# A change to a kernel

A Trainium2 kernel in raw Bass. Each change is traced through the code before it is run; then its result is given, and at the end why.

## The inputs

From the reference program:

~~~python
kernel_name = 'mk_adaln_d1_jaxref_r8_a5ae19'
~~~

The reference program's inputs, by name, type and shape:

~~~text
L0_attn_x: float32 [2, 1024, 128]
L0_attn_in_proj_f: float32 [512, 128]
L0_attn_conv_w_f: float32 [256, 4]
L0_attn_conv_b_f: float32 [256]
L0_attn_x_proj_f: float32 [96, 256]
L0_attn_dt_w_f: float32 [256, 64]
L0_attn_dt_b_f: float32 [256]
L0_attn_A_log_f: float32 [256, 16]
L0_attn_D_f: float32 [256]
L0_attn_out_proj_f: float32 [128, 256]
L0_attn_in_proj_b: float32 [512, 128]
L0_attn_conv_w_b: float32 [256, 4]
L0_attn_conv_b_b: float32 [256]
L0_attn_x_proj_b: float32 [96, 256]
L0_attn_dt_w_b: float32 [256, 64]
L0_attn_dt_b_b: float32 [256]
L0_attn_A_log_b: float32 [256, 16]
L0_attn_D_b: float32 [256]
L0_attn_out_proj_b: float32 [128, 256]
L0_attn_ln_w: float32 [128]
L0_attn_ln_b: float32 [128]
L0_ffn_Wg: float32 [8, 128]
L0_ffn_W1: float32 [8, 128, 512]
L0_ffn_b1: float32 [8, 512]
L0_ffn_W2: float32 [8, 512, 128]
L0_ffn_b2: float32 [8, 128]
L0_c: float32 [2, 128]
L0_wmod: float32 [128, 768]
~~~

## The kernel

This version passes the check below. Parts that the changes do not touch are left out, as marked.

~~~python
import numpy as np
import concourse.bass as bass
from concourse import mybir
from contextlib import ExitStack
NB, L, D = 2, 1024, 128
DI, DS, DC, DR = 256, 16, 4, 64
E, TOPK, F = 8, 64, 512
P = 128
NH = DI // P
NBLK = L // P
CH = 512
NCH = L // CH
BPC = CH // P
XD = DR + 2 * DS
NU = 2 * NB
NG = NU * DS
NT = NG * NH
PAD = DC - 1
FC = F // P
NPAIR = E // 2
EPS = 1e-5
NBIAS = 2 * NH
WPARTS = [("a_log", 2 * NH * DS), ("dskip", 2 * NH),
          ("in_x", 2 * DI), ("in_z", 2 * DI), ("xproj", 2 * NH * XD), ("outproj", 2 * NH * D),
          ("wg", E), ("b1", E * FC), ("b2", E), ("bias", 2 * NBIAS), ("convc", 2 * NH * DC)]
WAT, WCOLS = {}, 0
# ... lines 27 to 29 left out
CONVW_COLS = 2 * DC * DI
FIRST_ITEMS = ([("B", 0), ("B", 1), ("BT", 0)]
               + [("DT", j) for j in range(4)] + [("DV", 0), ("DV", 1), ("DU", 2), ("DU", 3)])
LAST_ITEMS = [("YT", j) for j in range(4)] + [("O", j) for j in range(2)]
NORM_ITEMS = [("LT", 0), ("LT", 1), ("LG", 0), ("ST", 0), ("QT", 0), ("QE", 0), ("CT", 0), ("PS", 0)]
NORM_AT = {9: 0, 10: 1, 24: 5, 25: 6}
SCALE_AT, GAIN_AT, ADD_AT, LNX_AT = 12, 14, 16, 31
POW_AT = (10, 25)
NORM_ITEM_AT = {("LT", 0): 1, ("LT", 1): 2, ("LG", 0): 4, ("ST", 0): 8, ("QT", 0): 16, ("QE", 0): 17, ("CT", 0): 25,
                ("PS", 0): 27}
SOFTMAX_AT = 7
LAST_GATES_AT = 11
QUARTERS_AT, EXPERTS_AT, CUT_AT = 10, 19, 24
NQ = 4
QL = L // NQ
NR = TOPK // 8
NPICK = 2 * NR - 1
def parts_of(kind):
    return 4 if kind == "X" else 1 if kind in ("QT", "QE", "CT") else 2
# ... lines 49 to 87 left out
PARTS, ENDS, SP_AT = schedule()
DIRECT = [DS * u + s for u, s in [(1, 4), (2, 4)]]
SCALED = [g for g in range(NG) if g not in DIRECT]
ORDER = [(k, j, 0) for k, j in FIRST_ITEMS]
ORDER += [it for it in ENDS if it is not None]
NLAST = len(ORDER)
ORDER += [(k, j, NU - 1) for k, j in LAST_ITEMS] + [(k, j, 1) for k, j in NORM_ITEMS]
NUMBER = {it: n for n, it in enumerate(ORDER)}
NFIRST = len(FIRST_ITEMS)
BY_ACT = ("B", "DT", "DU", "YT", "LT")
BY_DVE = ("DV", "X", "Z", "BT", "O", "LG", "ST", "QT", "QE", "CT", "PS")
def count_of(it, kinds):
    return sum(o[0] in kinds for o in ORDER[:NUMBER[it] + 1])
def directs(e):
    return sum(NH * g < e for g in DIRECT) * NH - (e // NH in DIRECT and e % NH == 1)
def dbu_count(e, i):
    return NCH * (e - directs(e)) + i + 1
def da_count(e, i):
    return e + directs(e) + i + 1
def product_at(e):
    u, t = divmod(e, DS * NH)
    if u + 1 == NU or t - SP_AT[u] not in (1, 2):
        return None
    return t - SP_AT[u] - 1
def build_block(nc, x_d, mod_d, wpack_d, bcast_d, dtw_d, w1_d, w2_d, crow_d, out_d):
    fp32 = mybir.dt.float32
    ALU = mybir.AluOpType
    ACT = mybir.ActivationFunctionType
    AX = mybir.AxisListType
    ctx = ExitStack()
    with ctx:
        def sb(name, shape):
            return ctx.enter_context(nc.sbuf_tensor(name, shape, fp32))
        def pb(name, shape):
            return ctx.enter_context(nc.psum_tensor(name, shape, fp32))
        def sem(name):
            return ctx.enter_context(nc.semaphore(name))
# ... lines 125 to 128 left out
        bias3 = ctx.enter_context(nc.sbuf_tensor("bias3", [3, 2, NH, P], mybir.dt.bfloat16))
        ones3 = ctx.enter_context(nc.sbuf_tensor("ones3", [3, 1], mybir.dt.bfloat16))
        part16 = ctx.enter_context(nc.sbuf_tensor("part16", [P, 2, NBIAS], mybir.dt.bfloat16))
# ... lines 132 to 156 left out
        ident = sb("ident", [P, P])
# ... lines 158 to 168 left out
        upto = ctx.enter_context(nc.sbuf_tensor("upto", [P, P], mybir.dt.bfloat16))
        ones16 = ctx.enter_context(nc.sbuf_tensor("ones16", [P, P], mybir.dt.bfloat16))
        marks = ctx.enter_context(nc.sbuf_tensor("marks", [P, NBLK, 2, E], mybir.dt.bfloat16))
        yT = pb("yT", [P, NH, NBLK, P])
        dBu = [pb(f"dBu{i}", [P, CH]) for i in range(3)]
        pro = pb("pro", [P, CH])
        def bank(it):
            n = NUMBER[it]
            if n >= NLAST:
                return [pro, dBu[1]][(n - NLAST) % 2]
            if n < NFIRST:
                return [pro, yT[:, 0, 0:BPC], yT[:, 0, BPC:NBLK], yT[:, 1, 0:BPC], yT[:, 1, BPC:NBLK]][n % 5]
            return pro
        def flat(b):
            return b[:, :] if len(b.shape) == 2 else b.rearrange("p n t -> p (n t)")
        def wait_x(eng, half, c, u):
            if u == 0:
                eng.wait_ge(x0_ready, half + 1)
            else:
                wait_item(eng, "X", half * NCH + c, u)
# ... lines 189 to 268 left out
        scattered = sem("scattered")
        x2_ready = sem("x2_ready")
# ... lines 271 to 273 left out
        def w(name, n=None):
            return wp[:, WAT[name]:WAT[name] + (dict(WPARTS)[name] if n is None else n)]
        def down_bank(q):
            return dBu[0] if q % 2 == 0 else dBu[2]
        def up_bank(q):
            return flat(yT[:, 0, q % 2 * BPC:(q % 2 + 1) * BPC])
        def dtb(dr, half):
            at = WAT["bias"] + NBIAS + dr * NH + half
            return wp[:, at:at + 1]
        def unit(u):
            return u // 2, u % 2, u % 2
        def wait_item(eng, *it):
            if it[0] in BY_ACT:
                eng.wait_ge(item_act, count_of(it, BY_ACT))
            else:
                eng.wait_ge(item_dve, count_of(it, BY_DVE))
        def chunks(u):
            return range(NCH) if u % 2 == 0 else range(NCH - 1, -1, -1)
        def wait_delta(eng, half, u):
            if u == 0:
                wait_item(eng, "DT", half * NCH + NCH - 1, 0)
            else:
                eng.wait_ge(delta_ready, NH * (u - 1) + half + 1)
        def xh(half):
            return yT[:, half].rearrange("p n t -> p (n t)")
# ... lines 299 to 301 left out
        outproj = w("outproj").rearrange("p (d h c) -> p d h c", d=2, h=NH)
# ... lines 303 to 353 left out
        def _(sp):
            def load_x(b):
                sp.dma_start(x[:, b], x_d[b].rearrange("(n p) d -> p n d", p=P)).then_inc(s_x[b], 16)
# ... lines 357 to 364 left out
            for g in range(NG):
# ... lines 366 to 372 left out
                if g == NG - DS // 2:
                    wait_item(sp, "X", 3, NU - 1)
                    sp.wait_ge(var_ready, 2)
                    wait_item(sp, "LG", 0, 0)
# ... lines 377 to 393 left out
        def _(g_):
            g_.memset(ident[:, :], 0.0).then_inc(s_c, 1)
            g_.memset(ones[:, :], 1.0).then_inc(s_c, 1)
            g_.memset(mhalf[:, :], -0.5).then_inc(s_c, 1)
# ... lines 398 to 416 left out
            def pool_du(half, u):
                _, _, par = unit(u)
                wait_delta(g_, half, u)
                for c in range(NCH):
                    wait_item(g_, "X", half * NCH + c, u)
                g_.tensor_tensor(du[:, half, :], delta[par][:, half, :], xc[par][:, half, :],
                                 ALU.mult).then_inc(du_ready, 1)
            def direct_product(e):
                k, half = DIRECT.index(e // NH), e % NH
                g_.wait_ge(bb_ready, 16 * (k + 1))
                g_.wait_ge(du_ready, NH * (e // (DS * NH)) + half + 1)
                g_.wait_ge(scan_done, NCH * (e - 2))
                g_.tensor_tensor(dA[:, e % 3, :], du[:, half, :], Bb[:, :], ALU.mult).then_inc(direct_ready, 1)
# ... lines 430 to 443 left out
            def first_gain():
                g_.wait_ge(first_scaled, 1)
                g_.tensor_tensor(acc[:, 0], acc[:, 0], g1[:, 0:1, :].to_broadcast([P, NBLK, D]), ALU.mult).then_inc(gained, 1)
            def first_add():
                g_.wait_ge(gained, 1)
                g_.tensor_tensor(x[:, 0], x[:, 0], acc[:, 0], ALU.add).then_inc(first_added, 1)
# ... lines 450 to 478 left out
        def _(act):
            cnt = [0]
            def then_wait(ins):
                cnt[0] += 1
                ins.then_inc(act_step, 1)
                act.wait_ge(act_step, cnt[0])
# ... lines 485 to 491 left out
            def modulate(b):
                act.wait_ge(xn_turned, b + 1)
                for c in range(NCH):
                    src = yT[:, 0, c * BPC:(c + 1) * BPC].rearrange("p n t -> p (n t)") if b == 0 else dBu[1 + c][:, :]
                    last = nc.scalar.activation(hT[:, b, PAD + c * CH:PAD + (c + 1) * CH], src, ACT.Identity,
                                                bias=modT[:, 0, b:b + 1], scale=modT[:, 1, b:b + 1])
                last.then_inc(ht_ready, 1)
            modulate(0)
            def item_a(kind, j, u):
# ... lines 501 to 519 left out
                elif kind == "DU":
                    nc.scalar.activation(duT[par][:, c * BPC:(c + 1) * BPC, half * P:(half + 1) * P],
                                         src.rearrange("p (n d) -> p n d", n=BPC), ACT.Copy).then_inc(item_act, 1)
                elif kind == "LT":
                    nc.scalar.activation(lnT[:, u, j * CH:(j + 1) * CH], src, ACT.Identity, bias=modT[:, 3, u:u + 1],
# ... lines 525 to 527 left out
            def softplus(u):
                _, _, par = unit(u)
                wait_item(act, "DT", NH * NCH - 1, u)
                for half in range(NH):
                    nc.scalar.activation(delta[par][:, half, :], pre[:, half, :], ACT.Softplus).then_inc(delta_ready, 1)
            def exp_tile(e):
                u, s, half = e // (DS * NH), e // NH % DS, e % NH
                _, dr, par = unit(u)
                if s == 0:
                    wait_delta(act, half, u)
                if e >= 3:
                    act.wait_ge(scan_done, NCH * (e - 2))
                nc.scalar.activation(dA[:, e % 3, :], delta[par][:, half, :], ACT.Exp,
                                     scale=Aneg[:, dr, half, s:s + 1]).then_inc(da_ready, 1)
            def exp_chunk(e, i):
                u, s, half = e // (DS * NH), e // NH % DS, e % NH
                _, dr, par = unit(u)
                q, c = NCH * e + i, chunks(u)[i]
                act.wait_ge(scan_done, q - 2)
                nc.scalar.activation(dBu[q % 3][:, :], delta[par][:, half, c * CH:(c + 1) * CH], ACT.Exp,
                                     scale=Aneg[:, dr, half, s:s + 1]).then_inc(da_ready, 1)
            def scale_block(g, n):
                u, s = divmod(g, DS)
                _, _, par = unit(u)
                return nc.scalar.activation(dBuT[:, SCALED.index(g) % 2, n, :], duT[par][:, n, :], ACT.Copy,
                                            scale=bT[:, par, n, s:s + 1])
            def scale_blocks(g, i):
                u = g // DS
                c = chunks(u)[i]
                if g % DS == 0 and i == 0:
                    wait_item(act, "DU", 3, u)
                    if u == 0:
                        wait_item(act, "DV", 1, 0)
                    wait_item(act, "BT", 0, u)
                if SCALED.index(g) >= 2:
                    old = SCALED[SCALED.index(g) - 2]
                    freed = list(chunks(old // DS)).index(c)
                    act.wait_ge(dbu_ready, dbu_count(NH * old + 1, freed))
                for n in range(c * BPC, (c + 1) * BPC):
                    last = scale_block(g, n)
                last.then_inc(dbut_ready, 1)
            def first_norm(k, dst, src):
                act.wait_ge(rstd_ready, k)
                for n in range(NBLK):
                    last = nc.scalar.activation(dst[:, 0, n, :], src[:, 0, n, :], ACT.Identity, bias=nmr[:, n:n + 1],
                                                scale=rstd[:, n:n + 1])
                return last
            def logits_exp(b):
                wait_item(act, "LG", 0, b)
                rs = slice(b * NBLK, (b + 1) * NBLK)
                nc.scalar.activation(lg[:, rs, :], lg[:, rs, :], ACT.Exp).then_inc(exp_ready, 1)
# ... lines 579 to 584 left out
            act.wait_ge(parts_turned, 1)
            nc.scalar.activation(bias3[:, :, :, :].rearrange("p d h c -> p (d h c)"), pro[0:3, :],
                                 ACT.Copy).then_inc(bias_ready, 1)
            for half in range(NH):
# ... lines 589 to 598 left out
            for e in range(NT):
                g, half = divmod(e, NH)
                direct = (e + 1) // NH in DIRECT
                u, t = divmod(e, DS * NH)
                since = t - SP_AT[u] if u + 1 < NU else -1
                if direct:
                    exp_chunk(e + 1, 0)
                elif e + 1 < NT and since not in (1, 2):
                    exp_tile(e + 1)
                if since == 0:
                    exp_tile(e + 2)
                first = g + 1 < NG and (g + 1) % DS == 0
                if half == 0:
                    if g + 1 < NG and g + 1 not in DIRECT:
                        scale_blocks(g + 1, 0 if first else 1)
                else:
                    if first:
                        scale_blocks(g + 1, 1)
                    if g + 2 < NG and (g + 2) % DS != 0 and g + 2 not in DIRECT:
                        scale_blocks(g + 2, 0)
                if direct:
                    exp_chunk(e + 1, 1)
                if e and ENDS[e - 1] is not None:
                    item_a(*ENDS[e - 1])
                if since == 0:
                    softplus(u + 1)
                    exp_tile(e + 3)
                if e == NH * DS * (NU - 2) + SCALE_AT:
                    first_norm(1, acc, acc).then_inc(first_scaled, 1)
                elif e == NH * DS * (NU - 2) + LNX_AT:
                    first_norm(2, lnx, x).then_inc(lnx_ready, 1)
                if e == NH * DS * (NU - 1) + SOFTMAX_AT - 1:
                    logits_exp(0)
            for k, j in LAST_ITEMS:
                item_a(k, j, NU - 1)
            def gathered_tokens(b):
                act.wait_ge(gathered, b + 1)
                nc.scalar.activation(exT[:, b, :], dBu[0][:, :], ACT.Identity,
                                     bias=modT[:, 3, b:b + 1], scale=modT[:, 4, b:b + 1]).then_inc(ext_ready, 1)
            def slots_softmax(b):
                act.wait_ge(slots_shifted, b + 1)
                nc.scalar.activation(slg[:, b], slg[:, b], ACT.Exp).then_inc(slots_exp, 1)
            def keep_turned(b, m):
                q, c = divmod(m, NCH)
                act.wait_ge(turned, b * 2 * NPAIR + m + 1)
                nc.scalar.activation(onehotT[:, b, q, c * BPC:(c + 1) * BPC, :], yT[:, 1, c * BPC:(c + 1) * BPC],
                                     ACT.Copy).then_inc(kept_act, 1)
            def keep_down(b, q):
                act.wait_ge(down_ready, b * NPAIR + q + 1)
                for e in (2 * q, 2 * q + 1):
                    last = nc.scalar.activation(eoT[:, e, :], down_bank(q)[:, e % 2 * TOPK:(e % 2 + 1) * TOPK], ACT.Identity,
                                                bias=b2g[:, b, e:e + 1], scale=modT[:, 5, b:b + 1])
                last.then_inc(eot_ready, 1)
            def hidden(b, q):
                act.wait_ge(up_ready, b * NPAIR + q + 1)
                if q >= 2:
                    act.wait_ge(down_ready, b * NPAIR + q - 1)
                for i in range(2):
                    for c in range(FC):
                        at = (i * FC + c) * TOPK
                        last = nc.scalar.activation(hid[:, q % 2, i, c, :], up_bank(q)[:, at:at + TOPK],
                                                    ACT.Gelu_apprx_tanh, bias=b1c[:, 2 * q + i, c:c + 1])
                last.then_inc(gelu_ready, 1)
            def keep_eo(b, q):
                act.wait_ge(gcol_ready, 1)
                act.wait_ge(eo_turned, b * NPAIR + q + 1)
                nc.scalar.activation(eo[:, b, q, :], down_bank(q)[:, P:2 * P], ACT.Copy,
                                     scale=gcol[:, b, q:q + 1]).then_inc(eo_ready, 1)
# ... lines 667 to 698 left out
        def _(dve):
            cnt = [0]
            def step(ins):
                cnt[0] += 1
                ins.then_inc(dve_step, 1)
                dve.wait_ge(dve_step, cnt[0])
            def x_stats(b):
                rows = range(b * NBLK, (b + 1) * NBLK)
                rs = slice(b * NBLK, (b + 1) * NBLK)
                dve.wait_ge(s_x[b], 16)
                for n in rows:
                    last = nc.vector.bn_stats(st[:, n, :], x[:, b, n % NBLK, :])
                step(last)
                for n in rows:
                    last = nc.vector.bn_aggr(mv[:, n, :], st[:, n, :])
                step(last)
                nc.vector.tensor_scalar(rstd[:, rs], mv[:, rs, 1], EPS, None, ALU.add).then_inc(xvar_ready, 1)
            def x_norm(b):
                dve.wait_ge(xrstd_ready, b + 1)
                for n in range(NBLK):
                    r = b * NBLK + n
                    last = nc.vector.tensor_scalar(acc[:, b, n, :], x[:, b, n, :], mv[:, r, 0:1], rstd[:, r:r + 1],
                                                   ALU.subtract, ALU.mult)
                last.then_inc(xn_ready, 1)
# ... lines 723 to 734 left out
            dve.wait_ge(mod_ready, 1)
            step(nc.vector.tensor_copy(modT[:, :, :], pro[:, 0:6 * NB].rearrange("p (j b) -> p j b", j=6)))
            nc.vector.tensor_scalar(modT[:, 1, :], modT[:, 1, :], 1.0, None, ALU.add)
            nc.vector.tensor_scalar(modT[:, 4, :], modT[:, 4, :], 1.0, None, ALU.add).then_inc(modt_ready, 1)
            nc.vector.tensor_copy(part16[:, 0, :], biasc).then_inc(scaled_ready, 1)
            def first_taps(half):
                dve.wait_ge(acc0_ready, half + 1)
                for k in range(DC - 2, -1, -1):
                    back = DC - 1 - k
                    ins = nc.vector.scalar_tensor_tensor(xc[0][:, half, back:L], xh(half)[:, 0:L - back],
                                                         convc[:, 0, half, k:k + 1], xc[0][:, half, back:L],
                                                         ALU.mult, ALU.add)
                    if k:
                        step(ins)
                    else:
                        ins.then_inc(taps_ready, 1)
            def first_x(half):
                dve.wait_ge(th0_ready, half + 1)
                nc.vector.scalar_tensor_tensor(xc[0][:, half, :], th0[half], 1.0, xc[0][:, half, :],
                                               ALU.add, ALU.mult).then_inc(x0_ready, 1)
            def first_du(half):
                wait_delta(dve, half, 0)
                nc.vector.tensor_tensor(du[:, half, :], delta[0][:, half, :], xc[0][:, half, :],
                                        ALU.mult).then_inc(du_ready, 1)
            def bias_parts():
                dve.wait_ge(scaled_ready, 1)
                step(nc.vector.tensor_copy(part32[:, :, 0], part16[:, 0, :]))
                step(nc.vector.tensor_tensor(part32[:, :, 2], biasc, part32[:, :, 0], ALU.subtract))
                step(nc.vector.tensor_copy(part16[:, 1, :], part32[:, :, 2]))
                step(nc.vector.tensor_copy(part32[:, :, 1], part16[:, 1, :]))
                nc.vector.tensor_tensor(part32[:, :, 2], part32[:, :, 2], part32[:, :, 1],
                                        ALU.subtract).then_inc(parts_ready, 1)
            def keep_gate_rows():
                dve.wait_ge(gab_ready, 1)
                nc.vector.tensor_copy(gtemp[:, 0, :], dBu[0][:, 0:NB * D]).then_inc(gab_kept, 1)
            def first_high_blocks():
                wait_item(dve, "BT", 0, 0)
                wait_item(dve, "DV", 1, 0)
                wait_item(dve, "DU", 3, 0)
                for n in range(NBLK // 2, NBLK):
                    last = nc.vector.tensor_scalar(dBuT[:, 0, n, :], duT[0][:, n, :], bT[:, 0, n, 0:1], None, ALU.mult)
                last.then_inc(high0_ready, 1)
            def tap_weights():
                dve.wait_ge(s_cw, 16)
                for dr in range(2):
                    for k in range(DC):
                        last = nc.vector.scalar_tensor_tensor(wtap[:, dr, k, :], convw[:, dr, k, :], 0.5, inx[:, dr, :],
                                                              ALU.mult, ALU.mult)
                last.then_inc(weights_ready, 1)
            def other_weights():
                nc.vector.tensor_scalar(wz, wz, 0.5, None, ALU.mult)
                dve.wait_ge(aexp_ready, 1)
                nc.vector.tensor_scalar(Aneg[:, :, :, :], Aneg[:, :, :, :], -1.0, None, ALU.mult)
                dve.wait_ge(s_c, 10)
                for dr in range(2):
                    for half in range(NH):
                        at = WAT["dskip"] + dr * NH + half
                        last = nc.vector.tensor_scalar(dskip[:, dr, half, :], ident[:, :], wp[:, at:at + 1], None, ALU.mult)
                last.then_inc(others_ready, 1)
            def clamp_gate(out, g, sign, size):
                step(nc.vector.tensor_scalar(sign, g, 0.0, 2.0, ALU.is_ge, ALU.mult))
                step(nc.vector.scalar_tensor_tensor(size, g, -1.0, g, ALU.mult, ALU.max))
                step(nc.vector.tensor_scalar(size, size, 0.25, None, ALU.max))
                step(nc.vector.scalar_tensor_tensor(out, sign, -1.0, size, ALU.add, ALU.mult))
            def gate_rows():
                dve.wait_ge(gab_kept, 1)
                clamp_gate(gtemp[:, 0, :], gtemp[:, 0, :], gtemp[:, 1, :], gtemp[:, 2, :])
            def gates():
                dve.wait_ge(s_v, 32)
                for b in range(NB):
                    ga = gtemp[:, 0, b * D:(b + 1) * D]
                    nc.vector.tensor_tensor(g1[:, b, :], ga, lnw, ALU.mult)
                    step(nc.vector.tensor_tensor(g0[:, b, :], ga, lnb, ALU.mult))
                clamp_gate(modT[:, 5, :], modT[:, 5, :], scT[:, 0, :], scT[:, 1, :])
                for b in range(NB):
                    nc.vector.tensor_scalar(b2g[:, b, :], w("b2"), modT[:, 5, b:b + 1], None, ALU.mult)
            def add_ln_b(b):
                step(nc.vector.tensor_tensor(x[:, b], x[:, b], g0[:, b:b + 1, :].to_broadcast([P, NBLK, D]), ALU.add))
            def item_v(kind, j, u):
                b, dr, par = unit(u)
                it = (kind, j, u)
                src = flat(bank(it))
                half, c = divmod(j, NCH)
                if kind == "X":
# ... lines 819 to 821 left out
                elif kind == "Z":
                    dve.wait_ge(tanh_ready, count_of(it, ("X", "Z")))
                    nc.vector.scalar_tensor_tensor(gz[par][:, 2 * j:2 * j + 2, :].rearrange("p n d -> p (n d)"),
                                                   Bb[:, 0:CH] if u == NU - 1 else th[:, :], 1.0, src,
                                                   ALU.add, ALU.mult).then_inc(item_dve, 1)
                elif kind == "DV":
                    dve.wait_ge(pro_ready, NUMBER[it] + 1)
                    nc.vector.tensor_copy(duT[par][:, c * BPC:(c + 1) * BPC, half * P:(half + 1) * P],
                                          src.rearrange("p (n d) -> p n d", n=BPC)).then_inc(item_dve, 1)
                elif kind == "BT":
                    dve.wait_ge(pro_ready, NUMBER[it] + 1)
# ... lines 833 to 842 left out
                elif kind == "ST":
                    dve.wait_ge(pro_ready, NUMBER[it] + 1)
                    nc.vector.tensor_copy(smT, src[0:NQ * E, 0:QL]).then_inc(item_dve, 1)
                    wait_item(dve, *it)
                elif kind == "QT":
                    dve.wait_ge(pro_ready, NUMBER[it] + 1)
                    nc.vector.tensor_copy(best4T, src[0:TOPK, 0:NQ * E]).then_inc(item_dve, 1)
# ... lines 850 to 874 left out
                elif kind == "O":
                    dst = acc[:, b, j * BPC:(j + 1) * BPC, :].rearrange("p n d -> p (n d)")
                    dve.wait_ge(pro_ready, NUMBER[it] + 1)
                    if dr == 0:
# ... lines 879 to 881 left out
            def norm_stage(b, stage):
# ... lines 883 to 885 left out
                if stage == 0:
                    wait_item(dve, "O", 1, 2 * b + 1)
                elif stage == 5 and b == 0:
                    dve.wait_ge(first_added, 1)
                if stage in (0, 5):
# ... lines 891 to 907 left out
            def scan_chunk(e, i):
                u, q = e // (DS * NH), NCH * e + i
                c = chunks(u)[i]
                direct = e // NH in DIRECT
                if i == 0 and e >= 3:
                    dve.wait_ge(hc_done, e - 2)
                if direct:
# ... lines 915 to 923 left out
                lo, hi = c * CH, (c + 1) * CH
                decay, inflow = dA[:, e % 3, lo:hi], dBu[q % 3][:, :]
                if direct:
                    decay, inflow = inflow, decay
# ... lines 928 to 933 left out
            def gate(u, half):
                _, _, par = unit(u)
                dve.wait_ge(yacc_done, NH * DS * (u + 1) - (NH - 1 - half))
                wait_item(dve, "Z", 3, u)
                at = gz[par][:, :, half * P:(half + 1) * P]
                nc.vector.tensor_tensor(at, yT[:, half], at, ALU.mult).then_inc(gate_done, 1)
            def softmax(b):
                rs = slice(b * NBLK, (b + 1) * NBLK)
                dve.wait_ge(exp_ready, b + 1)
                step(nc.vector.tensor_reduce(lsum[:, rs], lg[:, rs, :], AX.X, ALU.add))
                step(nc.vector.reciprocal(lsum[:, rs], lsum[:, rs]))
                nc.vector.tensor_tensor(sm[:, b], lg[:, rs, :], lsum[:, rs].unsqueeze(2).to_broadcast([P, NBLK, E]),
                                        ALU.mult).then_inc(sm_ready, 1)
            def pick_quarters(b, k):
                r, marking = divmod(k, 2)
                src = smT if r == 0 else smW
                row = best4[:, 8 * r:8 * r + 8]
                if marking:
                    step(nc.vector.match_replace(smW, row, src, -1.0))
                elif k == NPICK - 1:
                    nc.vector.max(row, src).then_inc(quarters_ready, 1)
                else:
                    step(nc.vector.max(row, src))
            def pick_experts(b, k):
                r, marking = divmod(k, 2)
                src = fold if r == 0 else foldW
                row = best[:, 8 * r:8 * r + 8]
                if marking:
                    step(nc.vector.match_replace(foldW, row, src, -1.0))
                else:
                    step(nc.vector.max(row, src))
            def cut_rows(b):
                last = best[:, TOPK - 1:TOPK]
                nc.vector.tensor_copy(spread[:, 0, :], last.to_broadcast([E, P])).then_inc(cut_ready, 1)
                step(nc.vector.tensor_scalar(same, best, last, None, ALU.is_equal))
                step(nc.vector.tensor_reduce(room, same, AX.X, ALU.add))
                nc.vector.tensor_copy(spread[:, 1, :], room.to_broadcast([E, P])).then_inc(room_ready, 1)
            def build_onehot(b, ns):
                wait_item(dve, "PS", 0, b)
                for n in ns:
                    nc.vector.tensor_tensor(onehot[:, b, n, :].rearrange("p (e k) -> p e k", e=E),
                                            posT[:, b, n, :].unsqueeze(2).to_broadcast([P, E, TOPK]),
                                            iotak[:, :].unsqueeze(1).to_broadcast([P, E, TOPK]),
                                            ALU.is_equal).then_inc(onehot_ready, 1)
            def slots_shift(b):
                slogits = dBu[0][:, 0:NPAIR * E].rearrange("p (q e) -> p q e", e=E)
                dve.wait_ge(slogits_ready, b + 1)
                step(nc.vector.tensor_reduce(smax[:, b], slogits, AX.X, ALU.max))
                nc.vector.tensor_tensor(slg[:, b], slogits, smax[:, b].unsqueeze(2).to_broadcast([P, NPAIR, E]),
                                        ALU.subtract).then_inc(slots_shifted, 1)
            def slots_weights(b):
                dve.wait_ge(slots_exp, b + 1)
                step(nc.vector.tensor_reduce(smax[:, b], slg[:, b], AX.X, ALU.add))
                step(nc.vector.reciprocal(smax[:, b], smax[:, b]))
                step(nc.vector.tensor_tensor(gtmp[:, b], slg[:, b], emask[:, :, :], ALU.mult))
                step(nc.vector.tensor_reduce(gcol[:, b], gtmp[:, b], AX.X, ALU.add))
                ins = nc.vector.tensor_tensor(gcol[:, b], gcol[:, b], smax[:, b], ALU.mult)
                if b == 0:
                    ins.then_inc(gcol_ready, 1)
                else:
                    step(ins)
            def add_experts(b):
                for c in range(NCH):
                    dve.wait_ge(scattered, NCH * b + c + 1)
                    ns = slice(c * BPC, (c + 1) * BPC)
                    nc.vector.tensor_tensor(x[:, b, ns, :], yT[:, 0, ns, :], x[:, b, ns, :], ALU.add).then_inc(x2_ready, 1)
            bias_parts()
# ... lines 1001 to 1020 left out
            for e in range(NT):
                g, half = divmod(e, NH)
                u, s = divmod(g, DS)
                scan_chunk(e, 0)
                if u > 0 and e % (NH * DS) in (1, 2):
                    gate(u - 1, e % (NH * DS) - 1)
                if e - NH * DS * (NU - 2) in NORM_AT:
                    norm_stage(0, NORM_AT[e - NH * DS * (NU - 2)])
                if e and ENDS[e - 1] is not None:
                    item_v(*ENDS[e - 1])
                scan_chunk(e, 1)
                if u == NU - 1:
                    t = e % (NH * DS)
                    if t == SOFTMAX_AT:
# ... lines 1035 to 1043 left out
            def last_product():
                e = NT - 1
                dve.wait_ge(cb_ready[(NG - 1) % 3], 16 * ((NG - 1) // 3 + 1))
                dve.wait_ge(yacc_done, e - 2)
                dve.wait_ge(scan_done, NCH * NT)
                nc.vector.tensor_tensor(hc[:, e % 3, :], hs[:, e % 3, :], Cb[:, (NG - 1) % 3, :],
                                        ALU.mult).then_inc(last_hc, 1)
            def shifted_norm(b):
                rows = range(b * NBLK, (b + 1) * NBLK)
                for r in rows:
                    last = nc.vector.scalar_tensor_tensor(acc[:, b, r % NBLK, :], acc[:, b, r % NBLK, :], mv[:, r, 0:1],
                                                          g1[:, b, :], ALU.subtract, ALU.mult)
                step(last)
            def add_norm(b):
                rows = range(b * NBLK, (b + 1) * NBLK)
                dve.wait_ge(rstd_ready, 2 * b + 1)
                for r in rows:
                    last = nc.vector.scalar_tensor_tensor(x[:, b, r % NBLK, :], acc[:, b, r % NBLK, :], rstd[:, r:r + 1],
                                                          x[:, b, r % NBLK, :], ALU.mult, ALU.add)
                step(last)
            last_product()
            gate(NU - 1, 0)
            gate(NU - 1, 1)
            build_onehot(0, range(NBLK))
            for k, j in LAST_ITEMS:
                item_v(k, j, NU - 1)
            norm_stage(1, 0)
            norm_stage(1, 1)
# ... lines 1072 to 1081 left out
            for k in range(NPICK):
                pick_quarters(1, k)
            item_v("QT", 0, 1)
            item_v("QE", 0, 1)
            for k in range(NPICK):
# ... lines 1087 to 1094 left out
            def keep_down(b, q):
                dve.wait_ge(down_ready, b * NPAIR + q + 1)
                for e in (2 * q, 2 * q + 1):
                    last = nc.vector.tensor_scalar(eoT[:, e, :], down_bank(q)[:, e % 2 * TOPK:(e % 2 + 1) * TOPK], modT[:, 5, b:b + 1],
                                                   b2g[:, b, e:e + 1], ALU.mult, ALU.add)
                last.then_inc(eot_ready, 1)
            def keep_eo(b, q):
                dve.wait_ge(eo_turned, b * NPAIR + q + 1)
                nc.vector.tensor_scalar(eo[:, b, q, :], down_bank(q)[:, P:2 * P], gcol[:, b, q:q + 1], None,
                                        ALU.mult).then_inc(eo_ready, 1)
            for q in range(NPAIR):
                dve.wait_ge(turned, 2 * NPAIR + 2 * q + 2)
                nc.vector.tensor_copy(onehotT[:, 1, q, BPC:NBLK, :], yT[:, 1, BPC:NBLK]).then_inc(kept_dve, 1)
                if q:
                    keep_down(1, q - 1)
# ... lines 1110 to 1116 left out
        def _(pe):
            def mm(out, lhsT, rhs, start, stop):
                return nc.tensor.matmul(out, lhsT, rhs, start=start, stop=stop, skip_group_check=True)
            def turn(out, in_, start, idn=None):
                return nc.tensor.matmul(out, in_, ident[:, :] if idn is None else idn, start=start, stop=True,
                                        is_transpose=True, skip_group_check=True)
            pe.wait_ge(s_c, 10)
            pe.wait_ge(siluc_ready, 1)
            for j in range(6):
                last = mm(pro[:, NB * j:NB * (j + 1)], wmod[:, j * D:(j + 1) * D], scT[:, 2, :], True, True)
            last.then_inc(mod_ready, 1)
            def turn_xn(b):
                pe.wait_ge(xn_ready, b + 1)
                for n in range(NBLK):
                    dst = yT[:, 0, n, :] if b == 0 else dBu[1 + n // BPC][:, n % BPC * P:(n % BPC + 1) * P]
                    last = turn(dst, acc[:, b, n, :], True)
                last.then_inc(xn_turned, 1)
# ... lines 1134 to 1136 left out
            for half in range(NH):
                for c in range(NCH):
                    last = mm(xh(half)[:, c * CH:(c + 1) * CH], inx[:, 0, half * P:(half + 1) * P],
                              hT[:, 0, PAD + c * CH:PAD + (c + 1) * CH], True, True)
                last.then_inc(xh_ready, 1)
            for b in range(NB):
                last = mm(dBu[0][:, b * D:(b + 1) * D], scB[:, b, :], wmod[:, 2 * D:3 * D], True, True)
            last.then_inc(gab_ready, 1)
            def turn_parts():
                pe.wait_ge(parts_ready, 1)
                pe.wait_ge(modt_ready, 1)
                for k in range(NBIAS):
                    last = turn(pro[0:3, k * P:(k + 1) * P], part32[:, k, :], True)
                last.then_inc(parts_turned, 1)
            def item_t(it, part):
                kind, j, u = it
                b, dr, par = unit(u)
                n_it = NUMBER[it]
                dst = flat(bank(it))
                half, c = divmod(j, NCH)
                if part == 0 and n_it >= 5:
                    wait_item(pe, *ORDER[n_it - (5 if n_it < NFIRST else 1 if n_it < NLAST + 1 else 2)])
                    if n_it == NFIRST:
                        for k in range(2, 6):
                            wait_item(pe, *ORDER[n_it - k])
                if kind == "X":
                    at = c * CH + (part if dr == 0 else 2 * PAD - part)
                    last = mm(dst, wtap[:, dr, part, half * P:(half + 1) * P], hT[:, b, at:at + CH], part == 0, False)
                    if part == DC - 1:
                        last = mm(dst, bias3[:, dr, half, :], ones3[:, 0:1].to_broadcast([3, CH]), False, True)
                elif kind == "Z":
                    at = PAD + (2 * j + part) * P
                    last = mm(dst[:, part * DI:(part + 1) * DI], hT[:, b, at:at + P], wz[:, dr, :], True, True)
                elif kind == "B":
                    if u == 0:
                        wait_x(pe, part, j, u)
                    elif part == 0:
                        for h in range(NH):
                            wait_x(pe, h, j, u)
                    last = mm(dst[0:XD, :], xproj[:, dr, part, :], xc[par][:, part, j * CH:(j + 1) * CH],
                              part == 0, part == NH - 1)
                elif kind == "BT":
                    if part == 0:
                        wait_item(pe, "B", 1, u)
                    for n in range(part * BPC, (part + 1) * BPC):
                        last = turn(dst[:, n * 2 * DS:(n + 1) * 2 * DS], xdbl[DR:XD, n * P:(n + 1) * P], True,
                                    ident[DR:XD, DR:XD])
                elif kind == "DT":
                    at = c * CH + part * CH // 2
                    last = mm(dst[:, part * CH // 2:(part + 1) * CH // 2], dtw[:, dr, half * P:(half + 1) * P],
                              xdbl[0:DR, at:at + CH // 2], True, True)
                elif kind in ("DU", "DV"):
# ... lines 1189 to 1193 left out
                elif kind == "YT":
                    if part == 0:
                        pe.wait_ge(gate_done, NH * (u + 1))
                    for i in (2 * part, 2 * part + 1):
                        last = turn(dst[:, i * P:(i + 1) * P], gz[par][:, c * BPC + i, half * P:(half + 1) * P], True)
                elif kind == "LT":
                    if part == 0:
                        pe.wait_ge(lnx_ready, u + 1)
                    for i in (2 * part, 2 * part + 1):
                        last = turn(dst[:, i * P:(i + 1) * P], lnx[:, u, j * BPC + i, :], True)
                elif kind == "LG":
                    if part == 0:
                        wait_item(pe, "LT", 1, u)
                    for n in range(part * BPC, (part + 1) * BPC):
                        last = mm(dst[:, n * E:(n + 1) * E], lnT[:, u, n * P:(n + 1) * P], w("wg"), True, True)
                elif kind == "ST":
                    if part == 0:
                        pe.wait_ge(sm_ready, u + 1)
                    last = turn(dst[0:NQ * E, part * P:(part + 1) * P], sm[:, u, part * NQ:(part + 1) * NQ, :], True)
                elif kind == "QT":
                    pe.wait_ge(quarters_ready, u + 1)
                    last = turn(dst[0:TOPK, 0:NQ * E], best4, True, ident[0:NQ * E, 0:NQ * E])
                elif kind == "QE":
                    wait_item(pe, "QT", 0, u)
                    for q in range(NQ):
                        last = turn(dst[0:E, q * TOPK:(q + 1) * TOPK], best4T[:, q * E:(q + 1) * E], True,
                                    ident[0:TOPK, 0:TOPK])
                elif kind == "CT":
                    pe.wait_ge(cut_ready, u + 1)
                    last = turn(dst[:, 0:E], spread[:, 0, :], True, ident[0:E, 0:E])
                elif kind == "PS":
                    if part == 0:
                        wait_item(pe, "CT", 0, u)
                        pe.wait_ge(upto_ready, 2)
                        mm(dst[:, 0:NBLK * 2 * E], upto[:, :], marks[:, :, :, :].rearrange("p n i e -> p (n i e)"), True, False)
                    lo = (0, 4, NBLK - 1)[part]
                    for n in range(lo, (0, 4, NBLK - 1)[part + 1]):
                        rest = NBLK - 1 - n
                        last = mm(dst[:, (n + 1) * 2 * E:NBLK * 2 * E].rearrange("p (n i) -> p n i", n=rest), ones16[:, :],
                                  marks[:, n:n + 1, :, :].rearrange("p n i e -> p n (i e)").to_broadcast([P, rest, 2 * E]),
                                  False, n == NBLK - 2)
                    if part == 1:
                        pe.wait_ge(room_ready, u + 1)
                        last = turn(dst[:, NBLK * 2 * E:NBLK * 2 * E + E], spread[:, 1, :], True, ident[0:E, 0:E])
                elif kind == "O":
                    if part == 0:
                        wait_item(pe, "YT", 3, u)
                    for i in (2 * part, 2 * part + 1):
                        n = j * BPC + i
                        o = dst[:, i * D:(i + 1) * D]
                        if dr == 0:
                            turn(o, hT[:, b, PAD + n * P:PAD + (n + 1) * P], True)
                        for h in range(NH):
                            last = mm(o, yg[:, h, n * P:(n + 1) * P], outproj[:, dr, h, :],
                                      dr == 1 and h == 0, h == NH - 1)
                if part == parts_of(kind) - 1:
                    last.then_inc(pro_ready, 1)
            def dbu_chunk(e, i):
                u, half = e // (DS * NH), e % NH
                g, q = e // NH, NCH * e + i
                c = chunks(u)[i]
                if e == 0 and i == 1:
                    pe.wait_ge(high0_ready, 1)
                elif half == 0:
                    pe.wait_ge(dbut_ready, max(NCH * SCALED.index(g) - 1, 0) + i + 1)
                if q >= 3:
                    pe.wait_ge(scan_done, q - 2)
                for k in range(BPC):
                    last = turn(dBu[q % 3][:, k * P:(k + 1) * P],
                                dBuT[:, SCALED.index(g) % 2, c * BPC + k, half * P:(half + 1) * P], True)
                last.then_inc(dbu_ready, 1)
            def y_start(u, half):
                _, dr, par = unit(u)
                if u > 0:
                    pe.wait_ge(gate_done, NH * (u - 1) + half + 1)
                for n in range(NBLK):
                    mm(yT[:, half, n, :], xc[par][:, half, n * P:(n + 1) * P], dskip[:, dr, half, :],
                       n % BPC == 0, True)
            def y_add(e):
                half = e % NH
                if e == NT - 1:
                    pe.wait_ge(last_hc, 1)
                else:
                    pe.wait_ge(hc_done, e + 1)
                for n in range(NBLK):
                    last = turn(yT[:, half, n, :], hc[:, e % 3, n * P:(n + 1) * P], False)
                last.then_inc(yacc_done, 1)
            def keep_going(bank, n):
                for _ in range(n):
                    mm(bank, ident[:, :], x[:, 0, 0:BPC, :].rearrange("p n d -> p (n d)"), True, True)
            turn_parts()
            turn_xn(1)
            pe.wait_ge(bias_ready, 1)
            for part in range(NH):
                for j in range(NCH):
                    item_t(("B", j, 0), part)
            for k, j in FIRST_ITEMS[NCH:]:
                if (k, j) == ("DT", 0):
                    pe.wait_ge(s_v, 32)
                for part in range(parts_of(k)):
                    item_t((k, j, 0), part)
            pe.wait_ge(ht_ready, 2)
            pe.wait_ge(weights_ready, 1)
            pe.wait_ge(others_ready, 1)
            pe.wait_ge(gab_kept, 1)
            for i in range(NCH):
                dbu_chunk(0, i)
            for e in range(NT):
                u, t = divmod(e, DS * NH)
                for i in range(NCH):
                    if e == NH * DS * (NU - 2) + SP_AT[NU - 2] + 1 and i == 1:
                        wait_item(pe, "DT", 3, NU - 1)
                        keep_going(pro[:, :], 4)
                    if e + 1 < NT and (e + 1) // NH not in DIRECT:
                        dbu_chunk(e + 1, i)
                for p in PARTS[e]:
                    item_t(*p)
                if t in (2, 3):
                    y_start(u, t - 2)
                if e >= 2:
                    y_add(e - 2)
            def gather(b, ns):
                for n in ns:
                    pe.wait_ge(onehot_ready, b * NBLK + n + 1)
                    last = mm(dBu[0][:, :], lnx[:, b, n, :], onehot[:, b, n, :], n == 0, n == NBLK - 1)
                if n == NBLK - 1:
                    last.then_inc(gathered, 1)
            def slot_logits(b):
                pe.wait_ge(ext_ready, b + 1)
                for q in range(NPAIR):
                    last = mm(dBu[0][:, q * E:(q + 1) * E], exT[:, b, q * P:(q + 1) * P], w("wg"), True, True)
                last.then_inc(slogits_ready, 1)
            def up(b, q):
                if q >= 2:
                    pe.wait_ge(gelu_ready, b * NPAIR + q - 1)
                for i in range(2):
                    for c in range(FC):
                        at = (i * FC + c) * TOPK
                        e = 2 * q + i
                        last = mm(up_bank(q)[:, at:at + TOPK], w1s[:, e, c * P:(c + 1) * P],
                                  exT[:, b, e * TOPK:(e + 1) * TOPK], True, True)
                last.then_inc(up_ready, 1)
            def down(b, q):
                pe.wait_ge(gelu_ready, b * NPAIR + q + 1)
                if q == 0:
                    pe.wait_ge(slots_shifted, b + 1)
                if q >= 2:
                    pe.wait_ge(eo_ready, b * NPAIR + q - 1)
                for i in range(2):
                    e = 2 * q + i
                    for c in range(FC):
                        last = mm(down_bank(q)[:, e % 2 * TOPK:(e % 2 + 1) * TOPK], w2s[e][:, c, :], hid[:, q % 2, i, c, :],
                                  c == 0, c == FC - 1)
                last.then_inc(down_ready, 1)
            def turn_onehot(b, m):
                q, c = divmod(m, NCH)
                if b == 0 and m >= 2:
                    pe.wait_ge(kept_act, m - 1)
                elif b == 1 and m < 2:
                    pe.wait_ge(kept_act, 2 * NPAIR)
                elif b == 1:
                    pe.wait_ge(kept_dve if c else kept_act, (0 if c else 2 * NPAIR) + m // 2)
                for n in range(c * BPC, (c + 1) * BPC):
                    last = turn(yT[:, 1, n, :], onehot[:, b, n, q * P:(q + 1) * P], True)
                last.then_inc(turned, 1)
            def turn_eo(b, q):
                pe.wait_ge(eot_ready, b * NPAIR + q + 1)
                last = turn(down_bank(q)[:, P:2 * P], eoT[:, 2 * q:2 * q + 2, :].rearrange("p e k -> p (e k)"), True)
                last.then_inc(eo_turned, 1)
            def experts(b):
                pe.wait_ge(x2_ready, 2)
                for q in range(NPAIR):
                    up(b, q)
                    turn_onehot(b, 2 * q)
                    turn_onehot(b, 2 * q + 1)
                    if q:
                        down(b, q - 1)
                    if q >= 2:
                        turn_eo(b, q - 2)
            def norm_items(items):
                for k, j in items:
                    for part in range(parts_of(k)):
                        item_t((k, j, 1), part)
            def scatter(b, q):
                if q == 0:
                    pe.wait_ge(gelu_ready, (b + 1) * NPAIR)
                    if b == 0:
                        pe.wait_ge(kept_act, 2 * NPAIR)
                    else:
                        pe.wait_ge(kept_act, 3 * NPAIR)
                        pe.wait_ge(kept_dve, NPAIR)
                pe.wait_ge(eo_ready, b * NPAIR + q + 1)
                for n in range(NBLK):
                    last = mm(yT[:, 0, n, :], onehotT[:, b, q, n, :], eo[:, b, q, :], q == 0 and n % BPC == 0,
                              q == NPAIR - 1)
                    if q == NPAIR - 1 and n % BPC == BPC - 1:
                        last.then_inc(scattered, 1)
            y_add(NT - 2)
            y_add(NT - 1)
            for k, j in LAST_ITEMS:
                for part in range(parts_of(k)):
                    item_t((k, j, NU - 1), part)
            gather(0, range(NBLK))
            turn_onehot(0, 0)
            turn_onehot(0, 1)
            slot_logits(0)
            pe.wait_ge(s_w1, 16)
            up(0, 0)
            turn_onehot(0, 2)
            turn_onehot(0, 3)
            up(0, 1)
            norm_items(NORM_ITEMS[0:2])
            turn_onehot(0, 4)
            turn_onehot(0, 5)
            norm_items(NORM_ITEMS[2:3])
            pe.wait_ge(s_w2, 48)
            down(0, 0)
            norm_items(NORM_ITEMS[3:4])
            up(0, 2)
            down(0, 1)
            turn_onehot(0, 6)
            turn_onehot(0, 7)
            turn_eo(0, 0)
            up(0, 3)
            norm_items(NORM_ITEMS[4:5])
            turn_eo(0, 1)
            norm_items(NORM_ITEMS[5:6])
            down(0, 2)
            scatter(0, 0)
            down(0, 3)
            turn_eo(0, 2)
            turn_eo(0, 3)
            norm_items(NORM_ITEMS[6:])
            for q in range(1, NPAIR):
                scatter(0, q)
            gather(1, range(NBLK))
            slot_logits(1)
            experts(1)
            down(1, NPAIR - 1)
            scatter(1, 0)
            turn_eo(1, NPAIR - 2)
            scatter(1, 1)
            turn_eo(1, NPAIR - 1)
            scatter(1, 2)
            scatter(1, 3)
def kernel(**inputs):
    import concourse.bacc as bacc
    from concourse.bass_utils import run_bass_kernel_spmd
    a = {k: np.asarray(v) for k, v in inputs.items()}
    def both(name, lay):
        return [lay(a[f"L0_attn_{name}_{d}"]) for d in "fb"]
    def halves(m):
        return m.reshape(NH, P, -1).transpose(1, 0, 2).reshape(P, -1)
    wpack = np.concatenate(
        both("A_log", halves) + both("D", halves)
        + both("in_proj", lambda m: m[:DI].T) + both("in_proj", lambda m: m[DI:].T)
        + both("x_proj", lambda m: halves(m.T)) + both("out_proj", lambda m: halves(m.T))
        + [a["L0_ffn_Wg"].T, a["L0_ffn_b1"].reshape(E, FC, P).transpose(2, 0, 1).reshape(P, -1), a["L0_ffn_b2"].T]
        + both("conv_b", halves) + both("dt_b", halves) + both("conv_w", halves), axis=1)
    bcast = np.concatenate(both("conv_w", lambda m: m.T.reshape(-1)) + [a["L0_attn_ln_w"], a["L0_attn_ln_b"]])
    dtw = np.stack(both("dt_w", lambda m: m.T), axis=1)
    arrays = {"x_in": a["L0_attn_x"], "mod_in": np.concatenate([a["L0_c"].T, a["L0_wmod"]], axis=1),
              "wpack_in": wpack, "bcast_in": bcast, "dtw_in": dtw,
              "w1_in": a["L0_ffn_W1"], "w2_in": a["L0_ffn_W2"]}
    arrays = {k: np.ascontiguousarray(v) for k, v in arrays.items()}
    nc = bacc.Bacc("TRN2", target_bir_lowering=False, num_devices=1)
    aps = [nc.dram_tensor(k, v.shape, mybir.dt.from_np(v.dtype), kind="ExternalInput").ap() for k, v in arrays.items()]
    crow = nc.dram_tensor("bc_rows", (NU, 2 * DS, L), mybir.dt.float32, kind="Internal").ap()
    out = nc.dram_tensor("out", (NB, L, D), mybir.dt.float32, kind="ExternalOutput").ap()
    build_block(nc, *aps, crow, out)
    r = run_bass_kernel_spmd(nc, [arrays], core_ids=[0])
    return r.results[0]["out"]
~~~

## The check

Each version is built for the chip and then run in the instruction-level simulator with its race detector on. The run must end, and the outputs must be finite and agree with the reference within bounds. A version can fail by a data race, a semaphore race, a deadlock, NaN or inf, wrong values, a read of memory that it has not written, or a refusal by the build. The simulator fills memory that was never written with NaN and refuses most reads of bytes that still belong to an earlier tile.

## Change 1, to the kernel above

~~~diff
--- before.py
+++ after.py
@@ -1280,7 +1280,7 @@
                 last.then_inc(yacc_done, 1)
             def keep_going(bank, n):
                 for _ in range(n):
-                    mm(bank, ident[:, :], x[:, 0, 0:BPC, :].rearrange("p n d -> p (n d)"), True, True)
+                    mm(bank, ident[:, :], w("outproj"), True, True)
             turn_parts()
             turn_xn(1)
             pe.wait_ge(bias_ready, 1)
@@ -1301,7 +1301,7 @@
             for e in range(NT):
                 u, t = divmod(e, DS * NH)
                 for i in range(NCH):
-                    if e == NH * DS * (NU - 2) + SP_AT[NU - 2] + 1 and i == 1:
+                    if e == NH * DS * (NU - 2) + SP_AT[NU - 2] + 2 and i == 1:
                         wait_item(pe, "DT", 3, NU - 1)
                         keep_going(pro[:, :], 4)
                     if e + 1 < NT and (e + 1) // NH not in DIRECT:
@@ -1405,6 +1405,7 @@
             norm_items(NORM_ITEMS[0:2])
             turn_onehot(0, 4)
             turn_onehot(0, 5)
+            keep_going(dBu[2][:, :], 1)
             norm_items(NORM_ITEMS[2:3])
             pe.wait_ge(s_w2, 48)
             down(0, 0)
@@ -1423,10 +1424,13 @@
             down(0, 3)
             turn_eo(0, 2)
             turn_eo(0, 3)
+            wait_item(pe, "QT", 0, 1)
+            keep_going(pro[:, :], 1)
             norm_items(NORM_ITEMS[6:])
             for q in range(1, NPAIR):
                 scatter(0, q)
             gather(1, range(NBLK))
+            keep_going(dBu[2][:, :], 1)
             slot_logits(1)
             experts(1)
             down(1, NPAIR - 1)
~~~

### Trace

1. The diff, hunk by hunk.
- Hunk 1: `keep_going` takes its moving operand from `w("outproj")` (in `wp`) instead of `x[:, 0, 0:BPC, :]`.
- Hunk 2: the in-loop `keep_going(pro[:, :], 4)` moves from `SP_AT[NU-2] + 1` to `+ 2`, still at `i == 1`.
- Hunk 3: one matmul into `dBu[2]` after `turn_onehot(0, 5)`.
- Hunk 4: a wait for item `("QT", 0, 1)` on `item_dve`, then one matmul into `pro`.
- Hunk 5: one matmul into `dBu[2]` between `gather(1, ...)` and `slot_logits(1)`.

2. Is the new operand legal? `("outproj", 2 * NH * D)` gives 2·2·128 = 512 columns, so the output is [128, 512] fp32, 2048 bytes: exactly one bank, the Trainium skill's limit for one matmul. `ident` is [128, 128] fp32. `w` belongs to `build_block`, so PE code sees it; PE already uses `w("wg")`.

3. Who writes those bytes? `wp` comes from a load in left-out lines. Item "O" reads the same region through `outproj[:, dr, h, :]`, and `inx`, `wz` and `xproj` name parts of the same pack. The in-loop call sits in unit NU-2 = 2, late in the kernel. No printed line writes the outproj columns; the printed scalings touch `wz`, `Aneg`, `dskip` and `wtap`. The old operand `x[:, 0]` is rewritten by `first_add`, so hunk 1 removes a read of a changing buffer.

4. Hunk 2: e = 64 + SP_AT[2] + 2. PE waits for `("DT", 3, 3)`, which covers the ACT evacuation of DT 3 from `pro`. Could a later item already occupy `pro`? All items between NFIRST and NLAST use `pro`. `PARTS[e]` is issued after the two `dbu_chunk` calls, so the move places `PARTS[SP_AT + 1]` before the fillers. A finished item there would be overwritten, or its reader would collide on the bank.

5. What does the print say of that slot? At `since == 0` ACT runs `softplus(u + 1)`, behind `wait_item(act, "DT", 3, u)`, so DT 3 must have ended by then. `pool_du` multiplies only after `wait_delta`, and the DU transposes depend on `du`. ACT skips `exp_tile(e + 1)` at since 1 and 2, having issued those tiles early, and Pool has products at the same two steps. This fits a gap in which DU is not ready. `schedule` is left out, so whether a Z or other item sits in `PARTS[SP_AT + 1]` cannot be shown; it remains an open risk, with no printed line placing one there.

6. Can the moved wait hang? DT 3 was issued in an earlier iteration and its ACT evacuation precedes softplus, so a later wait on a monotone count is no harder to meet.

7. Hunk 3, `dBu[2]`. The last scan inflow there is q = 254 (254 % 3 = 2). `last_product` waits `scan_done >= NCH * NT` before `last_hc`, and `y_add(NT - 1)` waits `last_hc`, so PE is past that read. Tail items alternate `[pro, dBu[1]]`; `gather(0)` uses `dBu[0]`. The first tail user of `dBu[2]` is `down(0, 1)`, later on PE, and its c = 0 matmul has start True. Matmuls complete in program order by the Trainium skill, so the filler's data is replaced before any reader is signalled.

8. Hunk 4. Offsets from NLAST: six LAST_ITEMS, LT 6 and 7, LG 8, ST 9, QT 10, QE 11, CT 12, PS 13. Even offsets use `pro`. QT's only reader is DVE's copy to `best4T`, counted by `item_dve`. QE is in `dBu[1]`. CT already begins with `wait_item(pe, *ORDER[n_it - 2])`, which is QT: the added wait has the same value at the same place, so no new cycle arises. CT's turn then starts fresh in `pro[:, 0:8]`.

9. Hunk 5: are `keep_down(0, 3)` and `keep_eo(0, 3)` finished with `dBu[2]`? `scatter(0, 3)` waits `eo_ready >= 4`, which follows `keep_eo` of q = 3; its `eo_turned` wait follows `turn_eo(0, 3)`, which waits `eot_ready >= 4` from `keep_down`. All precede `gather(1)` on PE. The next writer is `down(1, 1)`, starting with True. `slot_logits(1)` uses `dBu[0]`.

10. Fillers increment nothing, so no count shifts. Each open accumulation is untouched: scatter and `yT` live in other banks, and `gather` in `dBu[0]` is closed.

11. Weighing: hunks 1, 3, 4 and 5 close. The riskiest access is the moved write to `pro` at SP_AT + 2, ordered by `wait_item(pe, "DT", 3, NU - 1)` and dependent on an empty slot before it. If that slot held an item, a race on `pro` would be the first failure. A pass is the likelier forecast.

Verdict before the run: it passes the check (chance of passing: 80 in 100).

### Result

The version passed the check. It also gave the right result on a Trainium2 chip.

## Why change 1 passed

A near version failed with a data race:

~~~text
RaceCondition: Single-core race (core 0)
READ(x) without proper synchronization with prior op WRITE(x) which is DVE instruction #635, but this READ is only synchronized with DVE instructions through #634.
Prior Instruction I-3591 : DVE TensorTensor wait:S[scattered]>=1 out=[dt.float32@x_set:[[2048, 128], [1, 512]]] in=[dt.float32@yT_set:[[2048, 128], [1, 512]], dt.float32@x_set:[[2048, 128], [1, 512]]] op=AluOpType.add  update:S[x2_ready]++1
[cut]
~~~

From that version to this one:

~~~diff
--- before.py
+++ after.py
@@ -1281,5 +1281,5 @@
             def keep_going(bank, n):
                 for _ in range(n):
-                    mm(bank, ident[:, :], x[:, 0, 0:BPC, :].rearrange("p n d -> p (n d)"), True, True)
+                    mm(bank, ident[:, :], w("outproj"), True, True)
             turn_parts()
             turn_xn(1)
~~~

The easiest place to break was the new `keep_going(dBu[2][:, :], 1)` after `gather(1, range(NBLK))`. By then `scatter(0, 3)` has incremented `scattered`. DVE's `add_experts(0)` may therefore be writing `x[:, 0, ns, :]`, and PE waits for that write only later, with `pe.wait_ge(x2_ready, 2)` in `experts(1)`.

The line that keeps it right is `mm(bank, ident[:, :], w("outproj"), True, True)`: the filler no longer reads `x`. No printed compute line writes the outproj columns of `wp`; their load is left out.

The near version read `x[:, 0, 0:BPC, :]`. Its message gives the prior write I-3591 as a DVE add waiting on `scattered>=1`, updating `x2_ready`, with 512 elements per partition. That fits `add_experts(0)` at c = 0, whose 4 blocks of 128 are the same bytes. The cut message does not name the reader, but the one line that differs is the operand in `keep_going`, and this is the only `keep_going` call that PE issues after `scatter(0, 3)`, so the reader is this filler. The rule comes from the message: the read was ordered with DVE only through #634, one before the write.

In the kernel before the change the same `x` read stood only in the in-loop call, which PE issues before any `scatter`, so this DVE write could not yet start.

The trace in hindsight. Step 3 decided it in part: it saw that hunk 1 drops "a read of a changing buffer". It named only `first_add`, though, and missed `add_experts(0)`, the write in the message. Step 9 checked only `dBu[2]` at that call, and step 11 called the `pro` write riskiest, so the real risk was passed by.

The counts in steps 7 and 8 hold: 254 % 3 = 2, and QT is at offset 10, CT at 12.

Steps 5 and 6 rested on the left-out `schedule`. The pass settles that the moved fillers cause no failure in the simulator; the correct chip run is consistent with that. The near version had the same move, and its message does not concern `pro`.

To carry over. When a filler matmul is added at new places, check its moving operand as well as its bank: at each call, look for another engine's write to those bytes that the issuing engine waits for only later.
